# A change to a kernel

A Trainium2 kernel in raw Bass. Each change is traced through the code before it is run; then its result is given, and at the end why.

## The inputs

The reference program's inputs, by name, type and shape:

~~~text
x: float32 [4, 1024, 1024]
ctx_1024: float32 [4, 1024, 512]
L0_attn_w_qkv: float32 [1024, 3072]
L0_attn_w_out: float32 [1024, 1024]
L0_xattn_Wq: float32 [128, 512]
L0_xattn_bq: float32 [128]
L0_xattn_Wk: float32 [128, 512]
L0_xattn_bk: float32 [128]
L0_ffn_select_weight: float32 [8, 1024, 8]
L0_ffn_select_mean_diff: float32 [8, 1024]
L0_ffn_imp_center: float32 [8]
L0_ffn_imp_slope: float32 [8]
L0_ffn_lora_update: float32 [8, 1024, 8]
L0_ffn_lora_degen: float32 [8, 1024, 8]
L0_ffn_bias_w: float32 [8, 1024]
L0_ffn_debias_w: float32 [8, 1024]
~~~

## The kernel

This version passes the check below. Parts that the changes do not touch are left out, as marked.

~~~python
from contextlib import ExitStack
import concourse.bass as bass
from concourse import mybir
F32 = mybir.dt.float32
F32R = mybir.dt.float32r
BF16 = mybir.dt.bfloat16
F16 = mybir.dt.float16
I32 = mybir.dt.int32
ALU = mybir.AluOpType
ACT = mybir.ActivationFunctionType
AX_X = mybir.AxisListType.X
P = 128
BATCH, SEQ, DM = 4, 1024, 1024
HEADS, HD = 16, 64
PAIRS = HEADS // 2
TB = SEQ // P
KC = DM // P
CTX, CD = 512, 128
CC = CTX // P
CQ = SEQ // 4
EXPERTS, SEL, LOW = 8, 8, 8
FW = EXPERTS * SEL + EXPERTS * LOW + EXPERTS
GK = EXPERTS * LOW + EXPERTS
HALF = 512
EPS = 1e-5
PARTS = 4
UP_X, UP_A = 2.0 ** 10, 2.0 ** 14
NORM = 2.0 ** -24
Q_OUT = 2.0 ** -17
O_OUT = 2.0 ** -14
MASKED = -2.0 ** 110
LEAST = 2.0 ** -40
PE_BODY = """
    S2 P000+ P001+ P002+ S3 P003+ P010+ M1- S4 P011+ P012+ P013+ P100+ S5 P101+ P102+ P103+ P110+ M0 S6 WC++
    P111+ P112+ P113+ S7 P200+ P201+ P202+ P203+ P210+ P211+ P212+ S0+ S1+ P213+
"""
DVE_BODY = """
    X0 L70- L71- CL21 R0 X1 L00 L01 X2 R1 WL2+ L10 R2 X3 CL00+ L11 R3 OL1- X4 L20 L21 L30 L31 R4 CL01+
    X5 L40 L41 R5 CL10+ X6 OL0 WC++ L50 L51 R6 WL0++ CL11+ L60 L61 X7 WL1++ R7 CL20+
"""
ACT_BODY = """
# ... lines 42 to 44 left out
POOL_BODY = """
    WH2+ H00 H01 H10 H11 H20 H21 H30 H31 H40 H41 H50 H51 WH0++ H60 H61 WH1++ H70 H71
"""
SP_BODY = """
    WD2+ T0 T1 WS2+ T2 T3 T4 WD0++ T5 T6 WS0++ WS1++ WD1++ T7 V+
"""
PE_TAIL = """
# ... lines 52 to 56 left out
DVE_TAIL = """
# ... lines 58 to 66 left out
ACT_TAIL = """
# ... lines 68 to 72 left out
POOL_TAIL = """
# ... lines 74 to 78 left out
SP_TAIL = """
# ... lines 80 to 84 left out
PE_START = """
# ... lines 86 to 88 left out
DVE_START = """
# ... lines 90 to 92 left out
ACT_START = """
    AX0+ AX1+ AX2+ WN0+ AX3+ WN1+ AX4+ WN2+ AX5+ AX6+ AX7+ CH00+ CH10+ CH20+ CH01+ WN0++ WN1++ CH11+ WN2++ CH21+ WI0+++ WI1+++
"""
POOL_START = """
    AS0+ AS1+ AH0+ AS2+ AH1+ AS3+ AH2+ AS4+ AH3+ WH0+ AS5+ AH4+ WH1+ AS6+ AH5+ WH2+ AS7+ AH6+ AH7+ CF WH0++ WH1++
"""
SP_START = """
# ... lines 100 to 102 left out
ONCE = {
# ... lines 104 to 125 left out
def steps(text):
    order = []
    for word in text.split():
        name = word.rstrip("+-")
        kind = name.rstrip("0123456789")
        order.append((kind, tuple(int(c) for c in name[len(kind):]), word.count("+") - word.count("-")))
    return order
def decoder_layer(nc, x, w_qkv, w_out, ctx_t, w_ctx, b_ctx, w_ffn, v_ffn, w_up, center, slope, out):
    es = ExitStack()
    with es:
        def sem(name):
            return es.enter_context(nc.semaphore(name))
        def sems(names):
            return [sem(n) for n in names.split()]
        def sb(stack, name, shape, dt=F32):
            return stack.enter_context(nc.sbuf_tensor(name, shape, dt))
        ident = sb(es, "ident", [P, P])
        ident_bf = sb(es, "ident_bf", [P, P], BF16)
        mask_bf = sb(es, "mask_bf", [P, P], BF16)
        ffn16 = sb(es, "ffn16", [P, 2, KC, FW], F16)
        up_hi = sb(es, "up_hi", [GK, DM], F32R)
        up_lo = sb(es, "up_lo", [GK, DM], F32R)
        ffn_c = sb(es, "ffn_c", [P, FW])
        center_b = sb(es, "center_b", [P, EXPERTS])
        slope_b = sb(es, "slope_b", [P, EXPERTS])
        rank = sb(es, "rank", [P, EXPERTS])
        sizes = sb(es, "sizes", [P, 104])
        squares, power, up_w, back = sizes[:, 0:36], sizes[:, 36:63], sizes[:, 63:90], sizes[:, 90:101]
        neg_half, bias_c = sizes[:, 101:102], sizes[:, 102:104]
        c_out, c_ffn, c_ffn2 = (back[:, PAIRS + i:PAIRS + i + 1] for i in range(3))
        bn1, bn2, bn3 = (sb(es, f"bn{s}", [P, 2, 2, 6]) for s in (1, 2, 3))
        mv1, mv2, mv3 = (sb(es, f"mv{s}", [P, TB, 2]) for s in (1, 2, 3))
        ve1, ve2, ve3 = (sb(es, f"ve{s}", [P, TB]) for s in (1, 2, 3))
        rs1, rs2, rs3 = (sb(es, f"rs{s}", [P, TB]) for s in (1, 2, 3))
        sh1, sh2, sh3 = (sb(es, f"sh{s}", [P, TB]) for s in (1, 2, 3))
        peak, low, den, den_s, rden = (sb(es, n, [P, 2, 2 * TB]) for n in ("peak", "low", "den", "den_s", "rden"))
        c_peak, c_low, c_den, c_den_s, c_rden = (
# ... lines 163 to 167 left out
        o16 = r2[:, :].rearrange("p (t s k q) -> p t s k q", t=TB, s=2, k=KC)
        x1 = r2[:, :].bitcast(F32).rearrange("p (t d) -> p t d", t=TB)
        pt = r3[:, :]
        at = r3[:, :].rearrange("p (s k q) -> p s k q", s=2, k=KC)
# ... lines 172 to 180 left out
        vn = sb(es, "vn", [P, 2, 2, TB, P], F16)
        xh3 = vn[:, 1, :, :, :].rearrange("p s k d -> p s (k d)")
        probs0 = sb(es, "probs0", [P, 2 * SEQ])
        cn = xh1 = probs0[:, :].bitcast(F16).rearrange("p (s h d) -> p s h d", s=2, h=2)
        probs1 = sb(es, "probs1", [P, 2 * SEQ])
        probs = [probs0, probs1]
        pn = sb(es, "pn", [P, 2, 4 * SEQ], F16)
        xn2 = pn[:, 0, 0:2 * SEQ].bitcast(F32)
        xh2 = pn[:, 0, 2 * SEQ:4 * SEQ].rearrange("p (h d) -> p h d", h=2)
        t2 = pn[:, 1, :].rearrange("p (s h k t) -> p s h k t", s=2, h=2, k=KC)
        with ExitStack() as s1:
            sel_u = sb(s1, "sel_u", [P, EXPERTS * SEL])
            sel_sq = sb(s1, "sel_sq", [P, EXPERTS * SEL])
            g8 = sb(s1, "g8", [P, 12, EXPERTS])
            g1 = sb(s1, "g1", [P, 8])
            low_h = sb(s1, "low_h", [P, 2, GK])
            lt_hi = sb(s1, "lt_hi", [GK, P], F32R)
            lt_lo = sb(s1, "lt_lo", [GK, P], F32R)
        w_raw = sb(es, "w_raw", [P, 2, KC * P])
        x_res = w_raw
        ctx_raw = w_raw[:, :, :].rearrange("p s (c d) -> p s c d", c=CC)
        with ExitStack() as s2:
            wc_raw = sb(s2, "wc_raw", [P, 2, CC, CD])
            wc_hi = sb(s2, "wc_hi", [P, 2, CC, CD], F32R)
            wc_lo = sb(s2, "wc_lo", [P, 2, CC, CD], F32R)
        w16 = sb(es, "w16", [P, 3, 2, KC, P], F16)
        with ExitStack() as s3:
            qk_hi = sb(s3, "qk_hi", [P, 2, SEQ], F32R)
            qk_lo = sb(s3, "qk_lo", [P, 2, SEQ], F32R)
        with ExitStack() as s4:
            ffn_raw = sb(s4, "ffn_raw", [P, KC, FW])
            vec_raw = sb(s4, "vec_raw", [P, KC, 2 * EXPERTS])
            ffn_prod = sb(s4, "ffn_prod", [P, KC, FW])
            up_raw = sb(s4, "up_raw", [GK, DM])
            ones = sb(s4, "ones", [P, P])
        xn3 = sb(es, "xn3", [P, 2, DM])
        t3 = sb(es, "t3", [P, 2, 2, KC, P], F16)
        wo_raw = xn3[:, 0, :]
# ... lines 219 to 221 left out
        w_pairs = nc.dram_tensor("w_pairs", (3 * PAIRS, P, 2 * KC * P), F16).ap()
        wo_pairs = nc.dram_tensor("wo_pairs", (P, 2, KC, DM), F16).ap()
        ps_s = es.enter_context(nc.psum_tensor("ps_s", [P, 2, DM], F32))
        ps_p = es.enter_context(nc.psum_tensor("ps_p", [P, 2, HALF], F32))
        ps_o = es.enter_context(nc.psum_tensor("ps_o", [P, 2, HALF], F32))
        set_in, set_cst, set_prod, set_mm, set_free, set_split, set_hi = sems(
            "set_in set_cst set_prod set_mm set_free set_split set_hi")
        scan_in = [sem(f"scan_in{s}") for s in range(3)]
        scan_ok, own_ok, own_turn, own_step, own_up, grp_part, grp_turn, grp_step, grp_ok, up_o_ok = sems(
# ... lines 231 to 246 left out
        b_bn, b_mv, b_ve, b_rs, b_sh, b_xn, b_hi, b_lo, t2_in = sems("b_bn b_mv b_ve b_rs b_sh b_xn b_hi b_lo t2_in")
        d_bn, d_mv, d_ve, d_rs, d_sh, d_xn, d_hi, d_lo, t3_in = sems("d_bn d_mv d_ve d_rs d_sh d_xn d_hi d_lo t3_in")
        k_in, kh_ok, kl_ok, jh_ok, j_ok, g_mm, qh_ok, ql_ok = sems(
            "k_in kh_ok kl_ok jh_ok j_ok g_mm qh_ok ql_ok")
# ... lines 251 to 254 left out
        out_mm, x1_ok, xm_ok, x2_ok = sems("out_mm x1_ok xm_ok x2_ok")
        f_mm, f_step, f_z, f_e, f_w, f_g, f_x, l_turn, lt_ok, ll_ok, u_mm, y_ok, y_out = sems(
            "f_mm f_step f_z f_e f_w f_g f_x l_turn lt_ok ll_ok u_mm y_ok y_out")
        bodies = {e: steps(t) for e, t in zip("PE DVE ACT POOL SP".split(),
                                              (PE_BODY, DVE_BODY, ACT_BODY, POOL_BODY, SP_BODY))}
# ... lines 260 to 263 left out
        OF_PAIR = set("WI WN WC WD WS WH WL P CH CL V S X E H L T R M OH OL".split())
        def walk(engine, attend, rest):
            for kind, args, off in starts[engine]:
                if kind in OF_PAIR:
                    attend(kind, args, off - 1)
                else:
                    rest(kind, args, 0)
            for n in range(BATCH * PAIRS):
                b, p = divmod(n, PAIRS)
                for kind, args, off in (tails if p == PAIRS - 1 else bodies)[engine]:
                    if kind in OF_PAIR:
                        m = n + off
                        if p == 0 and off == 0 and kind in ("CH", "CL"):
                            continue
                        if m // PAIRS == b or p == PAIRS - 1 and 0 <= m < BATCH * PAIRS:
                            attend(kind, args, m)
                    elif b + off < BATCH:
                        rest(kind, args, b + off)
                    if off == 0:
                        for once, which, _ in steps(ONCE.get((engine, n, kind + "".join(map(str, args))), "")):
                            rest(once, which, n // PAIRS)
        def rows(j):
            return slice(HD * j, HD * j + HD)
        def half(h):
            return slice(h * HALF, (h + 1) * HALF)
        def block_of(t):
            return slice(t * P, (t + 1) * P)
        def scores(q):
            base = HALF * (q % 2) if q < PARTS else 0
            return slice(base, base + (q + 1) * P)
        def turn_of(n, t, h):
            return 6 * n + (3 * h + t if n == 0 else 2 * t + h)
        def proj_bank(n, t, h):
            return ps_s[:, 0, half(turn_of(n, t, h) % 2)] if n % PAIRS == 0 else ps_p[:, h, :]
        def raw(n, t):
            if n == 0 or n == 1 and t == 2:
                return first_raw[:, 3 if n else t, :]
            return w_raw[:, t, :] if t < 2 else xn3[:, 1, :]
        def x_in(T):
            return x1[:, T, :] if T < TB else c_probs[:, T % 2, :]
        def junk(n):
            return pt[:, 8 * SEQ:9 * SEQ].rearrange("p (t d) -> p t d", t=TB) if n < 2 else o16[:, :, 0, PAIRS - 1, :]
        def sum_of(n, t):
            c = 8 * t + n if n < 4 or t < 2 else 32 + n - 4
            return squares[:, c:c + 1]
        def scan_sum(e):
            c = 24 + e if e < 8 else 12 + e
            return squares[:, c:c + 1]
        def scale(n, t):
            return up_w[:, 3 * n + t:3 * n + t + 1]
        def sc(n):
            return back[:, n % PAIRS:n % PAIRS + 1]
        def ctx_bank(t):
            return ps_o[:, 1, t * CQ:(t + 1) * CQ]
        def out_bank(i):
            return ps_p[:, :, :].rearrange("p h d -> p (h d)") if i < 2 else ps_s[:, i % 2, :]
        def norm3(i):
            return xn3[:, i % 3, :] if i % 3 < 2 else w_raw[:, 1, :]
        def qk_part(n, t, s, cols):
            return qk16[n % 2][:, (2 * t + s) * SEQ + cols.start:(2 * t + s) * SEQ + cols.stop]
        def pn_part(q, j, s, width):
            at0 = (2 * j + s) * width
            return pn[:, q % 2, at0:at0 + width]
        def probs_part(q, j, width):
            return probs[q % 2][:, j * SEQ:j * SEQ + width]
        def room(q):
            g, i = divmod(q, PARTS)
            return (28 * i, 28) if g else (76 + 12 * i, 12)
        def turned(q):
            at0 = room(q)[0] * P
            return pt[:, at0:at0 + 4 * (q + 1) * P].rearrange("p (a q) -> p a q", q=P)
        def keys_of(g, j, s, kb):
            q, a = max(kb, PARTS * g), 2 * j + s
            at0, step = room(q)
            return bass.AP(pt.tensor, pt.offset + (at0 + a * (q + 1) + kb) * P,
                           [pt.ap[0], [(step + a) * P, PARTS * g + PARTS - q], [1, P]])
        def heads_out(g, s, p):
            return o16[:, PARTS * g:PARTS * g + PARTS, s, p, :]
        def heads_bank(g):
            return ps_o[:, g, :].rearrange("p (t q) -> p t q", q=P)
        with nc.Block() as block:
            @block.sync
            def _(sp):
# ... lines 347 to 386 left out
                def constants():
                    sp.dma_start(ffn_raw[:, :, :], w_ffn.rearrange("(k p) c -> p k c", p=P)).then_inc(set_in, 16)
                    sp.dma_start(vec_raw[:, :, :], v_ffn.rearrange("(k p) c -> p k c", p=P)).then_inc(set_in, 16)
                    sp.dma_start(up_raw[:, :], w_up).then_inc(set_in, 16)
                    sp.dma_start(center_b[:, :], center.broadcast_to([P, EXPERTS])).then_inc(set_in, 16)
                    sp.dma_start(slope_b[:, :], slope.broadcast_to([P, EXPERTS])).then_inc(set_in, 16)
                    sp.dma_start(bias_c[:, :], b_ctx).then_inc(set_in, 16)
                def rest(kind, a, b):
# ... lines 395 to 405 left out
                    T = TB * b + i
# ... lines 407 to 440 left out
                    elif kind == "JI":
# ... lines 442 to 445 left out
                        else:
                            sp.wait_ge(y_ok, TB * b)
                        sp.dma_start(ctx_raw[:, i % 2, :, :], ctx_t[b, :, :, i * CQ:(i + 1) * CQ]).then_inc(j_in[i % 2], 16)
                    elif kind == "RI":
# ... lines 450 to 466 left out
                    elif kind == "TT":
                        sp.wait_ge(d_lo, T + 1)
                        if i >= 2:
                            sp.wait_ge(f_mm, T - 1)
                        sp.dma_start_transpose(t3[:, i % 2, :, :, :].rearrange("p s k t -> p (s k) t"),
                                               xh3.rearrange("p s d -> p (s d)")).then_inc(t3_in, 16)
                    elif kind == "YO":
                        sp.wait_ge(y_ok, T + 1)
                        sp.dma_start(out[b, i], x1[:, i, :]).then_inc(y_out, 16)
                walk("SP", attend, rest)
                sp.wait_ge(set_in, 96)
                sp.wait_ge(y_out, 16 * TB * BATCH)
            @block.tensor
            def _(pe):
                def three(ps, lhs, rhs, ks, start=True, stop=True):
                    for k in ks:
                        (lh, ll), (rh, rl) = lhs(k), rhs(k)
                        pe.matmul(ps, lh, rh, start=start and k == ks[0], stop=False)
                        pe.matmul(ps, lh, rl, start=False, stop=False)
                        mm = pe.matmul(ps, ll, rh, start=False, stop=stop and k == ks[-1])
                    return mm
                def attend(kind, a, n):
                    b, p = divmod(n, PAIRS)
                    if kind == "P":
                        t, h, part = a
                        m = turn_of(n, t, h)
                        if part == 0:
# ... lines 494 to 505 left out
                            if p == 1 and t == 0 and b > 0:
                                pe.wait_ge(y_ok, TB * b)
                        mm = three(proj_bank(n, t, h), lambda c: (w16[:, t, 0, c, :], w16[:, t, 1, c, :]),
                                   lambda c: (xt[:, 0, c, half(h)], xt[:, 1, c, half(h)]),
# ... lines 510 to 512 left out
                    elif kind == "WC":
# ... lines 514 to 516 left out
                        if n == 0:
                            pe.wait_ge(set_cst, 2)
                        else:
                            pe.wait_ge(own_up, n)
# ... lines 521 to 573 left out
                def constants():
                    pe.wait_ge(set_prod, 1)
                    pe.wait_ge(set_cst, 1)
                    for k in range(KC):
                        mm = pe.matmul(ps_p[:, 0, 0:FW], ones[:, :], ffn_prod[:, k, :], start=k == 0, stop=k == KC - 1)
                    mm.then_inc(set_mm, 1)
                def rest(kind, a, b):
                    if kind == "SC":
                        j, = a
                        pe.wait_ge(grp_part, j + 1)
                        if j == 0:
                            pe.wait_ge(set_free, 1)
                            pe.transpose(ps_p[:, 0, 0:P], part_max[:, 0:1].broadcast_to([P, P]),
                                         ident[:, :]).then_inc(grp_turn, 1)
                        else:
                            pe.wait_ge(o_ok, 4)
                            pe.wait_ge(own_up, 4)
                            for t in range(2):
                                mm = pe.transpose(ps_o[:, 1, block_of(t)], part_max[:, 1 + t:2 + t].broadcast_to([P, P]),
                                                  ident[:, :])
                            mm.then_inc(grp_turn, 1)
                        return
# ... lines 596 to 599 left out
                    T = TB * b + i
# ... lines 601 to 610 left out
                    elif kind == "N":
# ... lines 612 to 616 left out
                        for t in range(2):
                            mm = three(ps_p[:, t, :], lambda c: (qk_hi[:, 0, block_of(i)], qk_lo[:, 0, block_of(i)]),
                                       lambda c: (qk_hi[:, 1, half(t)], qk_lo[:, 1, half(t)]), [0])
                        mm.then_inc(n_mm, 1)
# ... lines 621 to 647 left out
                                pe.wait_ge(x2_ok, T - 1)
                        mm = three(ps_s[:, i % 2, half(h)], lambda c: (t2[:, i % 2, 0, c, :], t2[:, i % 2, 1, c, :]),
                                   lambda c: (at[:, 0, c, half(h)], at[:, 1, c, half(h)]), list(range(KC)))
                        if h == 1:
                            mm.then_inc(xm_ok, 1)
                    elif kind == "F":
                        pe.wait_ge(t3_in, 16 * (T + 1))
                        if T > 0:
                            pe.wait_ge(f_g, T)
                        three(ps_o[:, 0, 0:FW], lambda c: (t3[:, i % 2, 0, c, :], t3[:, i % 2, 1, c, :]),
                              lambda c: (ffn16[:, 0, c, :], ffn16[:, 1, c, :]), list(range(KC))).then_inc(f_mm, 1)
                    elif kind == "D":
                        pe.wait_ge(f_g, T + 1)
                        if T > 0:
                            pe.wait_ge(ll_ok, T)
                        pe.transpose(ps_o[0:GK, 1, 0:P], low_h[:, i % 2, :], ident[:, :]).then_inc(l_turn, 1)
                    elif kind == "U":
                        pe.wait_ge(ll_ok, T + 1)
                        if i == 0:
                            pe.wait_ge(ce_ok, TB * (b + 1))
                        else:
                            pe.wait_ge(y_ok, T)
                        for t in range(2):
                            mm = three(ps_p[:, t, :], lambda c: (lt_hi[:, :], lt_lo[:, :]),
                                       lambda c: (up_hi[:, half(t)], up_lo[:, half(t)]), [0])
                        mm.then_inc(u_mm, 1)
                walk("PE", attend, rest)
            @block.scalar
            def _(act):
                def attend(kind, a, n):
                    b, p = divmod(n, PAIRS)
                    if kind == "CH":
# ... lines 680 to 687 left out
                        else:
                            if n > 0:
                                act.wait_ge(v_in, 16 * n)
                            to = vt16[:, 0, half(h)]
                        act.activation(to, proj_bank(n, t, h), ACT.Copy, scale=Q_OUT).then_inc(ch_ok, 1)
                    elif kind == "WI":
                        t, = a
# ... lines 695 to 719 left out
                    elif kind == "OH":
# ... lines 721 to 724 left out
                        if n == 0:
                            act.wait_ge(a_lo, TB)
                        act.activation(heads_out(g, 0, p), heads_bank(g), ACT.Copy, scale=O_OUT).then_inc(oh_ok, 1)
                def rest(kind, a, b):
                    if kind == "SN":
# ... lines 730 to 737 left out
                    T = TB * b + i
# ... lines 739 to 742 left out
                    elif kind == "KH":
                        act.wait_ge(k_in, 16 * (b + 1))
                        act.activation(wc_hi[:, :, :, :], wc_raw[:, :, :, :], ACT.Copy).then_inc(kh_ok, 1)
                    elif kind == "JH":
                        act.wait_ge(j_in[i % 2], 16 * (2 * b + i // 2 + 1))
                        if i > 0:
                            act.wait_ge(g_mm, 8 * b + 2 * i)
                        else:
                            act.wait_ge(s_ok, TB * (PAIRS * (b + 1) - 1))
                        act.activation(ctx_hi[:, :, :], ctx_raw[:, i % 2, :, :], ACT.Copy).then_inc(jh_ok, 1)
                    elif kind == "QH":
                        act.wait_ge(g_mm, 8 * b + 2 * i + 2)
# ... lines 755 to 759 left out
                    elif kind == "CE":
# ... lines 761 to 763 left out
                        else:
                            act.wait_ge(n_lo, T - 1)
                        act.activation(c_probs[:, i % 2, :], ps_p[:, :, :].rearrange("p h d -> p (h d)"), ACT.Exp,
                                       bias=c_low[:, i:i + 1], scale=1.0, accum_out=c_den[:, i:i + 1]).then_inc(ce_ok, 1)
                    elif kind == "LX":
                        act.wait_ge(b_sh, T + 1)
                        if i > 0:
                            act.wait_ge(b_lo, T)
                        else:
                            for s in range(2):
                                act.wait_ge(t_in[s], 16 * 4 * PAIRS * (b + 1))
                        act.activation(xn2, x1[:, i, :], ACT.Identity, bias=sh2[:, i:i + 1],
                                       scale=rs2[:, i:i + 1]).then_inc(b_xn, 1)
                    elif kind == "TX":
                        act.wait_ge(d_sh, T + 1)
                        if i >= 3:
                            act.wait_ge(f_x, T - 2)
                        else:
                            act.wait_ge(n_mm, TB * (b + 1))
                        act.activation(norm3(i), x1[:, i, :], ACT.Identity, bias=sh3[:, i:i + 1],
                                       scale=rs3[:, i:i + 1]).then_inc(d_xn, 1)
                    elif kind == "GE":
                        act.wait_ge(f_z, T + 1)
                        act.activation(g8[:, 5, :], g8[:, 4, :], ACT.Exp, scale=-1.0).then_inc(f_e, 1)
                    elif kind == "WHI":
                        act.wait_ge(l_turn, T + 1)
                        if T > 0:
                            act.wait_ge(u_mm, T)
                        act.activation(lt_hi[:, :], ps_o[0:GK, 1, 0:P], ACT.Copy).then_inc(lt_ok, 1)
                walk("ACT", attend, rest)
            @block.vector
            def _(dve):
                def pair_rest(to, bank, scale, rounded, ok):
                    dve.scalar_tensor_tensor(out=to, in0=bank, scalar=scale, in1=rounded, op0=ALU.mult,
                                             op1=ALU.subtract).then_inc(ok, 1)
                def stats(src, bn, mv, T, ok_bn, ok_mv):
                    for h in range(2):
                        ins = dve.bn_stats(bn[:, T % 2, h, :], src[:, half(h)])
                    ins.then_inc(ok_bn, 1)
                    dve.wait_ge(ok_bn, T + 1)
                    dve.bn_aggr(mv, bn[:, T % 2, :, :].rearrange("p h c -> p (h c)")).then_inc(ok_mv, 1)
                def attend(kind, a, n):
                    b, p = divmod(n, PAIRS)
                    if kind == "WL":
# ... lines 808 to 839 left out
                    elif kind == "R":
                        q, = a
                        Q, r = TB * n + q, slice(2 * q, 2 * q + 2)
                        dve.wait_ge(e_ok, 2 * Q + 2)
                        dve.tensor_scalar(den_s[:, n % 2, r], den[:, n % 2, r], 1.0 / UP_A, None,
                                          ALU.mult).then_inc(den_ok, 1)
                        dve.wait_ge(den_ok, Q + 1)
# ... lines 847 to 857 left out
                def powers(c, greatest, step, count):
                    w = c.stop - c.start
                    def then(ins, i):
                        ins.then_inc(step, 1)
                        dve.wait_ge(step, count + i)
# ... lines 863 to 868 left out
                    else:
                        then(dve.tensor_scalar(size[:, 0:w], whole_max[:, 0:w], LEAST, None, ALU.max), 2)
                        then(dve.tensor_scalar(power[:, c].bitcast(I32), size[:, 0:w].bitcast(I32), 0x7F800000, None,
                                               ALU.bitwise_and), 3)
                    then(dve.reciprocal(inverse[:, 0:w], power[:, c]), 4)
                def own_scales(n):
                    c = 3 * n
                    dve.wait_ge(own_turn, n + 1)
                    powers(slice(c, c + 3), (ps_o[:, 1, 0:3 * P], True), own_step, 4 * n)
                    dve.tensor_scalar(up_w[:, c:c + 3], inverse[:, :], 2.0 ** 13, None, ALU.mult)
                    dve.tensor_scalar(sc(n), power[:, c:c + 1], power[:, c + 1:c + 2], 2.0 ** -15, ALU.mult,
                                      ALU.mult)
                    dve.drain().then_inc(own_up, 1)
                    dve.wait_ge(own_up, n + 1)
                def out_sizes():
                    dve.wait_ge(own_ok, 12)
                    dve.wait_ge(scan_ok, 12)
                    dve.tensor_reduce(part_max[:, 1:3], squares[:, 16:32].rearrange("p (g i) -> p g i", i=8), AX_X,
                                      ALU.max).then_inc(grp_part, 1)
                def out_scales():
                    dve.wait_ge(grp_turn, 2)
                    powers(slice(25, 27), (ps_o[:, 1, 0:2 * P], True), grp_step, 4)
                    dve.tensor_copy(up_w[:, 25:26], inverse[:, 0:1])
                    dve.tensor_scalar(up_w[:, 26:27], inverse[:, 1:2], 2.0 ** 13, None, ALU.mult)
                    dve.tensor_scalar(c_out, power[:, 25:26], power[:, 26:27], 2.0 ** -19, ALU.mult, ALU.mult)
                    dve.drain().then_inc(grp_ok, 1)
                    dve.wait_ge(grp_ok, 2)
                def ffn_scale():
                    c = slice(24, 25)
                    dve.wait_ge(grp_turn, 1)
                    powers(c, (ps_p[:, 0, 0:P], False), grp_step, 0)
                    dve.tensor_scalar(up_w[:, c], inverse[:, 0:1], 2.0 ** 13, None, ALU.mult)
                    dve.tensor_scalar(c_ffn, power[:, c], 2.0 ** -23, None, ALU.mult)
                    dve.tensor_scalar(c_ffn2, power[:, c], -2.0 ** -22, None, ALU.mult)
                    dve.drain().then_inc(grp_ok, 1)
                    dve.wait_ge(grp_ok, 1)
                def constants():
                    dve.wait_ge(set_in, 96)
                    for lo_c, hi_c, src in ((0, 64, 0), (64, 128, EXPERTS)):
                        dve.tensor_tensor(
                            ffn_prod[:, :, lo_c:hi_c].rearrange("p k (n s) -> p k n s", s=SEL),
                            ffn_raw[:, :, lo_c:hi_c].rearrange("p k (n s) -> p k n s", s=SEL),
                            vec_raw[:, :, src:src + EXPERTS].unsqueeze(3).broadcast_to([P, KC, EXPERTS, SEL]), ALU.mult)
                    dve.tensor_tensor(ffn_prod[:, :, 128:FW], ffn_raw[:, :, 128:FW], vec_raw[:, :, 0:EXPERTS],
                                      ALU.mult).then_inc(set_prod, 1)
                    dve.tensor_reduce(part_max[:, 0:1], ffn_raw[:, :, :].rearrange("p k c -> p (k c)"), AX_X, ALU.max,
                                      apply_absolute_value=True).then_inc(grp_part, 1)
                    dve.tensor_copy(up_hi[:, :], up_raw[:, :]).then_inc(set_split, 1)
                    dve.wait_ge(set_split, 1)
                    dve.tensor_tensor(up_lo[:, :], up_raw[:, :], up_hi[:, :].bitcast(F32), ALU.subtract)
                    dve.wait_ge(set_mm, 1)
                    dve.tensor_copy(ffn_c[:, :], ps_p[:, 0, 0:FW]).then_inc(set_free, 1)
                def ffn_rest():
                    dve.wait_ge(set_hi, 1)
                    dve.scalar_tensor_tensor(out=ffn16[:, 1, :, :], in0=ffn_raw[:, :, :], scalar=up_w[:, 24:25],
                                             in1=ffn16[:, 0, :, :], op0=ALU.mult, op1=ALU.subtract)
                STEPS = 13
                def gate_step(ins, T, count):
                    ins.then_inc(f_step, 1)
                    dve.wait_ge(f_step, T * STEPS + count)
                def gate_scores(T, i):
                    ps = ps_o[:, 0, 0:FW]
                    dve.wait_ge(f_mm, T + 1)
                    gate_step(dve.scalar_tensor_tensor(out=sel_u[:, :], in0=ps[:, 0:64], scalar=c_ffn, in1=ffn_c[:, 0:64],
                                                       op0=ALU.mult, op1=ALU.subtract), T, 1)
                    dve.tensor_tensor(sel_sq[:, :], sel_u[:, :], sel_u[:, :], ALU.mult)
                    gate_step(dve.tensor_scalar(g1[:, 0:1], mv3[:, i, 1:2], float(DM) / UP_X ** 2, rs3[:, i:i + 1], ALU.mult,
                                                ALU.mult), T, 2)
                    gate_step(dve.tensor_scalar(g1[:, 1:2], g1[:, 0:1], rs3[:, i:i + 1], None, ALU.mult), T, 3)
                    dve.tensor_reduce(g8[:, 0, :], sel_sq[:, :].rearrange("p (n s) -> p n s", s=SEL), AX_X, ALU.add)
                    gate_step(dve.scalar_tensor_tensor(out=g8[:, 1, :], in0=ps[:, 128:FW], scalar=c_ffn2,
                                                       in1=ffn_c[:, 128:FW], op0=ALU.mult, op1=ALU.add), T, 4)
                    gate_step(dve.tensor_scalar(g8[:, 2, :], g8[:, 1, :], g1[:, 1:2], None, ALU.add), T, 5)
                    gate_step(dve.reciprocal(g8[:, 1, :], g8[:, 2, :]), T, 6)
                    gate_step(dve.tensor_tensor(g8[:, 3, :], g8[:, 0, :], g8[:, 1, :], ALU.mult), T, 7)
                    gate_step(dve.tensor_tensor(g8[:, 2, :], g8[:, 3, :], center_b[:, :], ALU.subtract), T, 8)
                    dve.tensor_tensor(g8[:, 4, :], g8[:, 2, :], slope_b[:, :], ALU.mult).then_inc(f_z, 1)
                    dve.scalar_tensor_tensor(out=low_h[:, i % 2, 0:64], in0=ps[:, 64:128], scalar=c_ffn, in1=ffn_c[:, 64:128],
                                             op0=ALU.mult, op1=ALU.subtract)
                def gate_choice(T, i):
                    dve.wait_ge(f_e, T + 1)
                    gate_step(dve.tensor_scalar(g8[:, 6, :], g8[:, 5, :], 1.0, None, ALU.add), T, 9)
                    gate_step(dve.reciprocal(g8[:, 7, :], g8[:, 6, :]), T, 10)
                    gate_step(dve.tensor_reduce(g1[:, 2:3], g8[:, 7, :], AX_X, ALU.max), T, 11)
                    dve.tensor_scalar(g1[:, 4:5], g1[:, 2:3], -1.0 / UP_X, 1.0 / UP_X, ALU.mult, ALU.add)
                    gate_step(dve.scalar_tensor_tensor(out=g8[:, 8, :], in0=g8[:, 7, :], scalar=g1[:, 2:3], in1=rank[:, :],
                                                       op0=ALU.is_equal, op1=ALU.mult), T, 12)
                    gate_step(dve.tensor_reduce(g1[:, 3:4], g8[:, 8, :], AX_X, ALU.max), T, 13)
                    dve.tensor_scalar(low_h[:, i % 2, 64:GK], g8[:, 8, :], g1[:, 3:4], g1[:, 2:3], ALU.is_equal,
                                      ALU.mult).then_inc(f_w, 1)
                    dve.wait_ge(f_w, T + 1)
                    lh = low_h[:, i % 2, 0:64].rearrange("p (n h) -> p n h", h=LOW)
                    dve.tensor_tensor(lh, lh, low_h[:, i % 2, 64:GK].unsqueeze(2).broadcast_to([P, EXPERTS, LOW]),
                                      ALU.mult).then_inc(f_g, 1)
                    dve.scalar_tensor_tensor(out=x1[:, i, :], in0=norm3(i), scalar=g1[:, 4:5], in1=x1[:, i, :],
                                             op0=ALU.mult, op1=ALU.add).then_inc(f_x, 1)
                def rest(kind, a, b):
                    i, = a if a else (0,)
                    T = TB * b + i
                    if kind == "SM":
                        out_sizes()
                    elif kind == "SC":
                        if i == 0:
                            ffn_scale()
                        else:
                            out_scales()
                    elif kind == "CS":
                        constants()
                    elif kind == "CF":
                        ffn_rest()
                    elif kind == "VF":
# ... lines 980 to 988 left out
                    elif kind == "AL":
                        dve.wait_ge(a_hi, T + 1)
                        dve.tensor_tensor(xh1[:, T % 2, 1, :], x_in(T), xh1[:, T % 2, 0, :],
                                          ALU.subtract).then_inc(a_lo, 1)
                    elif kind == "VL":
                        dve.wait_ge(woh_ok, i + 1)
                        pair_rest(wo16[:, i % 2, 1, :], wo_raw, up_o[:, i:i + 1], wo16[:, i % 2, 0, :], wo_ok)
                    elif kind == "KL":
                        dve.wait_ge(kh_ok, b + 1)
                        dve.tensor_tensor(wc_lo[:, :, :, :], wc_raw[:, :, :, :], wc_hi[:, :, :, :].bitcast(F32),
                                          ALU.subtract).then_inc(kl_ok, 1)
                    elif kind == "JL":
                        dve.wait_ge(jh_ok, 4 * b + i + 1)
                        dve.tensor_tensor(ctx_lo[:, :, :], ctx_raw[:, i % 2, :, :], ctx_hi[:, :, :].bitcast(F32),
                                          ALU.subtract).then_inc(j_ok, 1)
                    elif kind == "QL":
                        if b == 0 and i == 0:
# ... lines 1006 to 1008 left out
                        for t in range(2):
                            r = slice(i * CQ, (i + 1) * CQ)
                            dve.scalar_tensor_tensor(out=qk_lo[:, t, r], in0=ctx_bank(t), scalar=bias_c[:, t:t + 1],
                                                     in1=qk_hi[:, t, r].bitcast(F32), op0=ALU.add,
                                                     op1=ALU.subtract).then_inc(ql_ok, 1)
                    elif kind == "CX":
                        c = slice(i, i + 1)
                        dve.wait_ge(n_mm, T + 1)
                        dve.tensor_reduce(c_peak[:, c], ps_p[:, :, :].rearrange("p h d -> p (h d)"), AX_X,
                                          ALU.max).then_inc(n_peak, 1)
                        dve.wait_ge(n_peak, T + 1)
                        dve.tensor_scalar(c_low[:, c], c_peak[:, c], -1.0, None, ALU.mult).then_inc(n_low, 1)
                    elif kind == "CR":
                        c = slice(i, i + 1)
                        dve.wait_ge(ce_ok, T + 1)
                        dve.tensor_scalar(c_den_s[:, c], c_den[:, c], 1.0 / UP_A, None, ALU.mult).then_inc(n_den, 1)
                        dve.wait_ge(n_den, T + 1)
                        dve.reciprocal(c_rden[:, c], c_den_s[:, c]).then_inc(n_r, 1)
# ... lines 1027 to 1029 left out
                    elif kind == "RA":
                        dve.wait_ge(out_mm, T + 1)
                        dve.wait_ge(xr_in[i % 2], 16 * (T // 2 + 1))
                        dve.scalar_tensor_tensor(out=x1[:, i, :], in0=out_bank(i), scalar=c_out, in1=x_res[:, i % 2, :],
                                                 op0=ALU.mult, op1=ALU.add).then_inc(x1_ok, 1)
                    elif kind == "LB":
                        dve.wait_ge(x1_ok, T + 1)
                        stats(x1[:, i, :], bn2, mv2[:, i, :], T, b_bn, b_mv)
                    elif kind == "LL":
                        dve.wait_ge(b_hi, T + 1)
                        dve.tensor_tensor(xh2[:, 1, :], xn2, xh2[:, 0, :], ALU.subtract).then_inc(b_lo, 1)
                    elif kind == "XB":
                        dve.wait_ge(xm_ok, T + 1)
                        dve.scalar_tensor_tensor(out=x1[:, i, :], in0=ps_s[:, i % 2, :], scalar=1.0 / (UP_X * UP_A),
                                                 in1=x1[:, i, :], op0=ALU.mult, op1=ALU.add).then_inc(x2_ok, 1)
                    elif kind == "TB":
                        dve.wait_ge(x2_ok, T + 1)
                        stats(x1[:, i, :], bn3, mv3[:, i, :], T, d_bn, d_mv)
                    elif kind == "TL":
                        dve.wait_ge(d_hi, T + 1)
                        dve.tensor_tensor(xh3[:, 1, :], norm3(i), xh3[:, 0, :], ALU.subtract).then_inc(d_lo, 1)
                    elif kind == "GA":
                        gate_scores(T, i)
                    elif kind == "GB":
                        gate_choice(T, i)
                    elif kind == "WLO":
                        dve.wait_ge(lt_ok, T + 1)
                        dve.tensor_tensor(lt_lo[:, :], ps_o[0:GK, 1, 0:P], lt_hi[:, :].bitcast(F32),
                                          ALU.subtract).then_inc(ll_ok, 1)
                    elif kind == "Y":
                        dve.wait_ge(u_mm, T + 1)
                        dve.wait_ge(f_x, T + 1)
                        dve.tensor_tensor(x1[:, i, :], ps_p[:, :, :].rearrange("p h d -> p (h d)"), x1[:, i, :],
                                          ALU.add).then_inc(y_ok, 1)
                walk("DVE", attend, rest)
            @block.gpsimd
            def _(pool):
                def rounded(to, src, scale, ok):
                    pool.tensor_scalar(to, src, scale, 1.0, ALU.mult, ALU.mult).then_inc(ok, 1)
                def sigma(T, mv, ve, rs, sh, ok_mv, ok_ve, ok_rs, ok_sh):
                    pool.wait_ge(ok_mv, T + 1)
                    pool.tensor_scalar(ve, mv[:, 1:2], EPS, UP_X ** -2, ALU.add, ALU.mult).then_inc(ok_ve, 1)
                    pool.wait_ge(ok_ve, T + 1)
                    pool.tensor_tensor(rs, ve, neg_half[:, :], ALU.pow).then_inc(ok_rs, 1)
                    pool.wait_ge(ok_rs, T + 1)
                    pool.tensor_scalar(sh, mv[:, 0:1], rs, -1.0, ALU.mult, ALU.mult).then_inc(ok_sh, 1)
                def attend(kind, a, n):
                    b, p = divmod(n, PAIRS)
                    if kind == "WH":
# ... lines 1079 to 1096 left out
                def rest(kind, a, b):
                    if kind == "CF":
                        pool.wait_ge(grp_ok, 1)
                        pool.tensor_scalar(ffn16[:, 0, :, :], ffn_raw[:, :, :], up_w[:, 24:25], 1.0, ALU.mult,
                                           ALU.mult).then_inc(set_hi, 1)
                        return
                    i, = a
                    T = TB * b + i
                    if kind == "AS":
                        sigma(T, mv1[:, i, :], ve1[:, i:i + 1], rs1[:, i:i + 1], sh1[:, i:i + 1], a_mv, a_ve, a_rs, a_sh)
                    elif kind == "AH":
                        pool.wait_ge(a_xn, T + 1)
                        if T >= 2:
                            pool.wait_ge(xt_in[T % 2], 16 * (T // 2))
                        if i < 2 and b > 0:
                            for s in range(2):
                                pool.wait_ge(at_in[s], 16 * 4 * b)
                        rounded(xh1[:, T % 2, 0, :], x_in(T), 1.0, a_hi)
                    elif kind == "VH":
                        pool.wait_ge(wo_in, 16 * (i + 1))
                        pool.wait_ge(up_o_ok, i // 2 + 1)
                        if i >= 2:
                            pool.wait_ge(wo_st[i % 2], 16 * (i // 2))
                        rounded(wo16[:, i % 2, 0, :], wo_raw, up_o[:, i:i + 1], woh_ok)
                    elif kind == "CHI":
                        pool.wait_ge(n_r, T + 1)
                        if i < 2:
                            pool.wait_ge(l_ok, 2 * TB * PAIRS * (b + 1))
                        else:
                            pool.wait_ge(at_in[i % 2], 16 * (T // 2))
                        rounded(cn[:, i % 2, 0, :], c_probs[:, i % 2, :], c_rden[:, i:i + 1], n_hi)
                    elif kind == "LS":
                        sigma(T, mv2[:, i, :], ve2[:, i:i + 1], rs2[:, i:i + 1], sh2[:, i:i + 1], b_mv, b_ve, b_rs, b_sh)
                    elif kind == "LH":
                        pool.wait_ge(b_xn, T + 1)
                        if T > 0:
                            pool.wait_ge(t2_in, 16 * T)
                        rounded(xh2[:, 0, :], xn2, 1.0, b_hi)
                    elif kind == "TS":
                        sigma(T, mv3[:, i, :], ve3[:, i:i + 1], rs3[:, i:i + 1], sh3[:, i:i + 1], d_mv, d_ve, d_rs, d_sh)
                    elif kind == "TH":
                        pool.wait_ge(d_xn, T + 1)
                        if T > 0:
                            pool.wait_ge(t3_in, 16 * T)
                        rounded(xh3[:, 0, :], norm3(i), 1.0, d_hi)
                pool.memset(ones[:, :], 1.0)
                pool.memset(neg_half[:, :], -0.5)
                for n in range(EXPERTS):
                    pool.memset(rank[:, n:n + 1], float(EXPERTS - n))
                pool.memset(ident[:, :], 0.0)
                pool.memset(ident_bf[:, :], 0.0)
                pool.memset(mask_bf[:, :], 0.0)
                pool.drain().then_inc(set_cst, 1)
                pool.wait_ge(set_cst, 1)
                for m in (ident, ident_bf):
                    pool.affine_select(out=m[:, :], in_=m[:, :], compare_op=ALU.not_equal, fill=1.0,
                                       base=0, pattern=[[-1, P]], channel_multiplier=1)
                pool.affine_select(out=mask_bf[:, :], in_=mask_bf[:, :], compare_op=ALU.is_ge, fill=MASKED,
                                   base=0, pattern=[[-1, P]], channel_multiplier=1)
                pool.drain().then_inc(set_cst, 1)
                walk("POOL", attend, rest)
def kernel(x, ctx_1024, L0_attn_w_qkv, L0_attn_w_out, L0_xattn_Wq, L0_xattn_bq, L0_xattn_Wk, L0_xattn_bk,
           L0_ffn_select_weight, L0_ffn_select_mean_diff, L0_ffn_imp_center, L0_ffn_imp_slope,
           L0_ffn_lora_update, L0_ffn_lora_degen, L0_ffn_bias_w, L0_ffn_debias_w):
    import numpy as np
    import concourse.bacc as bacc
    from concourse.bass_utils import run_bass_kernel_spmd
    def by_columns(w, n):
        return np.asarray(w).transpose(1, 0, 2).reshape(DM, n)
    w = np.asarray(L0_attn_w_qkv).reshape(2, CC, P, 3, PAIRS, P).transpose(4, 3, 2, 0, 1, 5)
    arrays = {
        "x": np.asarray(x).reshape(BATCH, TB, P, DM),
        "w_qkv": w.reshape(3 * PAIRS, P, 2, CC, P),
        "w_out": np.asarray(L0_attn_w_out).reshape(KC, P, DM),
        "ctx_t": np.asarray(ctx_1024).transpose(0, 2, 1).reshape(BATCH, CC, P, SEQ).transpose(0, 2, 1, 3),
        "w_ctx": np.stack([np.asarray(m).T.reshape(CC, P, CD) for m in (L0_xattn_Wq, L0_xattn_Wk)]).transpose(2, 0, 1, 3),
# ... lines 1173 to 1175 left out
        "v_ffn": np.concatenate([np.asarray(L0_ffn_select_mean_diff).T, np.asarray(L0_ffn_debias_w).T], axis=1),
        "w_up": np.concatenate([np.asarray(L0_ffn_lora_degen).transpose(0, 2, 1).reshape(EXPERTS * LOW, DM),
                                np.asarray(L0_ffn_bias_w)], axis=0),
        "center": np.asarray(L0_ffn_imp_center).reshape(1, EXPERTS),
        "slope": np.asarray(L0_ffn_imp_slope).reshape(1, EXPERTS),
    }
    arrays = {n: np.ascontiguousarray(a) for n, a in arrays.items()}
    nc = bacc.Bacc("TRN2", target_bir_lowering=False, num_devices=1)
    args = [nc.dram_tensor(f"in_{n}", a.shape, mybir.dt.from_np(a.dtype), kind="ExternalInput").ap()
            for n, a in arrays.items()]
    out = nc.dram_tensor("out", (BATCH, TB, P, DM), F32, kind="ExternalOutput").ap()
    decoder_layer(nc, *args, out)
    result = run_bass_kernel_spmd(nc, [{f"in_{n}": a for n, a in arrays.items()}], core_ids=[0])
    return result.results[0]["out"].reshape(BATCH, SEQ, DM)
~~~

## The check

Each version is built for the chip and then run in the instruction-level simulator with its race detector on. The run must end, and the outputs must be finite and agree with the reference within bounds. A version can fail by a data race, a semaphore race, a deadlock, NaN or inf, wrong values, a read of memory that it has not written, or a refusal by the build. The simulator fills memory that was never written with NaN and refuses most reads of bytes that still belong to an earlier tile.

## Change 1, to the kernel above

~~~diff
--- before.py
+++ after.py
@@ -21,6 +21,7 @@
 EXPERTS, SEL, LOW = 8, 8, 8
 FW = EXPERTS * SEL + EXPERTS * LOW + EXPERTS
 GK = EXPERTS * LOW + EXPERTS
+GR = GK + 1
 HALF = 512
 EPS = 1e-5
 PARTS = 4
@@ -143,8 +144,8 @@
         ident_bf = sb(es, "ident_bf", [P, P], BF16)
         mask_bf = sb(es, "mask_bf", [P, P], BF16)
         ffn16 = sb(es, "ffn16", [P, 2, KC, FW], F16)
-        up_hi = sb(es, "up_hi", [GK, DM], F32R)
-        up_lo = sb(es, "up_lo", [GK, DM], F32R)
+        up_hi = sb(es, "up_hi", [GR, DM], F32R)
+        up_lo = sb(es, "up_lo", [GR, DM], F32R)
         ffn_c = sb(es, "ffn_c", [P, FW])
         center_b = sb(es, "center_b", [P, EXPERTS])
         slope_b = sb(es, "slope_b", [P, EXPERTS])
@@ -193,9 +194,9 @@
             sel_sq = sb(s1, "sel_sq", [P, EXPERTS * SEL])
             g8 = sb(s1, "g8", [P, 12, EXPERTS])
             g1 = sb(s1, "g1", [P, 8])
-            low_h = sb(s1, "low_h", [P, 2, GK])
-            lt_hi = sb(s1, "lt_hi", [GK, P], F32R)
-            lt_lo = sb(s1, "lt_lo", [GK, P], F32R)
+            low_h = sb(s1, "low_h", [P, 2, GR])
+            lt_hi = sb(s1, "lt_hi", [GR, P], F32R)
+            lt_lo = sb(s1, "lt_lo", [GR, P], F32R)
         w_raw = sb(es, "w_raw", [P, 2, KC * P])
         x_res = w_raw
         ctx_raw = w_raw[:, :, :].rearrange("p s (c d) -> p s c d", c=CC)
@@ -660,7 +661,7 @@
                         pe.wait_ge(f_g, T + 1)
                         if T > 0:
                             pe.wait_ge(ll_ok, T)
-                        pe.transpose(ps_o[0:GK, 1, 0:P], low_h[:, i % 2, :], ident[:, :]).then_inc(l_turn, 1)
+                        pe.transpose(ps_o[0:GR, 1, 0:P], low_h[:, i % 2, :], ident[:, :]).then_inc(l_turn, 1)
                     elif kind == "U":
                         pe.wait_ge(ll_ok, T + 1)
                         if i == 0:
@@ -777,7 +778,7 @@
                     elif kind == "TX":
                         act.wait_ge(d_sh, T + 1)
                         if i >= 3:
-                            act.wait_ge(f_x, T - 2)
+                            act.wait_ge(d_lo, T - 2)
                         else:
                             act.wait_ge(n_mm, TB * (b + 1))
                         act.activation(norm3(i), x1[:, i, :], ACT.Identity, bias=sh3[:, i:i + 1],
@@ -789,7 +790,7 @@
                         act.wait_ge(l_turn, T + 1)
                         if T > 0:
                             act.wait_ge(u_mm, T)
-                        act.activation(lt_hi[:, :], ps_o[0:GK, 1, 0:P], ACT.Copy).then_inc(lt_ok, 1)
+                        act.activation(lt_hi[:, :], ps_o[0:GR, 1, 0:P], ACT.Copy).then_inc(lt_ok, 1)
                 walk("ACT", attend, rest)
             @block.vector
             def _(dve):
@@ -913,9 +914,10 @@
                                       ALU.mult).then_inc(set_prod, 1)
                     dve.tensor_reduce(part_max[:, 0:1], ffn_raw[:, :, :].rearrange("p k c -> p (k c)"), AX_X, ALU.max,
                                       apply_absolute_value=True).then_inc(grp_part, 1)
-                    dve.tensor_copy(up_hi[:, :], up_raw[:, :]).then_inc(set_split, 1)
+                    dve.wait_ge(set_cst, 1)
+                    dve.tensor_copy(up_hi[0:GK, :], up_raw[:, :]).then_inc(set_split, 1)
                     dve.wait_ge(set_split, 1)
-                    dve.tensor_tensor(up_lo[:, :], up_raw[:, :], up_hi[:, :].bitcast(F32), ALU.subtract)
+                    dve.tensor_tensor(up_lo[0:GK, :], up_raw[:, :], up_hi[0:GK, :].bitcast(F32), ALU.subtract)
                     dve.wait_ge(set_mm, 1)
                     dve.tensor_copy(ffn_c[:, :], ps_p[:, 0, 0:FW]).then_inc(set_free, 1)
                 def ffn_rest():
@@ -956,12 +958,13 @@
                     gate_step(dve.tensor_reduce(g1[:, 3:4], g8[:, 8, :], AX_X, ALU.max), T, 13)
                     dve.tensor_scalar(low_h[:, i % 2, 64:GK], g8[:, 8, :], g1[:, 3:4], g1[:, 2:3], ALU.is_equal,
                                       ALU.mult).then_inc(f_w, 1)
+                    dve.tensor_scalar(low_h[:, i % 2, GK:GR], sh3[:, i:i + 1], g1[:, 4:5], None, ALU.mult)
+                    dve.tensor_scalar(ve3[:, i:i + 1], rs3[:, i:i + 1], g1[:, 4:5], 1.0, ALU.mult,
+                                      ALU.add).then_inc(f_x, 1)
                     dve.wait_ge(f_w, T + 1)
                     lh = low_h[:, i % 2, 0:64].rearrange("p (n h) -> p n h", h=LOW)
                     dve.tensor_tensor(lh, lh, low_h[:, i % 2, 64:GK].unsqueeze(2).broadcast_to([P, EXPERTS, LOW]),
                                       ALU.mult).then_inc(f_g, 1)
-                    dve.scalar_tensor_tensor(out=x1[:, i, :], in0=norm3(i), scalar=g1[:, 4:5], in1=x1[:, i, :],
-                                             op0=ALU.mult, op1=ALU.add).then_inc(f_x, 1)
                 def rest(kind, a, b):
                     i, = a if a else (0,)
                     T = TB * b + i
@@ -1054,13 +1057,14 @@
                         gate_choice(T, i)
                     elif kind == "WLO":
                         dve.wait_ge(lt_ok, T + 1)
-                        dve.tensor_tensor(lt_lo[:, :], ps_o[0:GK, 1, 0:P], lt_hi[:, :].bitcast(F32),
+                        dve.tensor_tensor(lt_lo[:, :], ps_o[0:GR, 1, 0:P], lt_hi[:, :].bitcast(F32),
                                           ALU.subtract).then_inc(ll_ok, 1)
                     elif kind == "Y":
                         dve.wait_ge(u_mm, T + 1)
                         dve.wait_ge(f_x, T + 1)
-                        dve.tensor_tensor(x1[:, i, :], ps_p[:, :, :].rearrange("p h d -> p (h d)"), x1[:, i, :],
-                                          ALU.add).then_inc(y_ok, 1)
+                        dve.scalar_tensor_tensor(out=x1[:, i, :], in0=x1[:, i, :], scalar=ve3[:, i:i + 1],
+                                                 in1=ps_p[:, :, :].rearrange("p h d -> p (h d)"), op0=ALU.mult,
+                                                 op1=ALU.add).then_inc(y_ok, 1)
                 walk("DVE", attend, rest)
             @block.gpsimd
             def _(pool):
@@ -1143,6 +1147,8 @@
                 pool.memset(neg_half[:, :], -0.5)
                 for n in range(EXPERTS):
                     pool.memset(rank[:, n:n + 1], float(EXPERTS - n))
+                pool.memset(up_hi[EXPERTS * LOW:GR, :], 1.0)
+                pool.memset(up_lo[EXPERTS * LOW:GR, :], 0.0)
                 pool.memset(ident[:, :], 0.0)
                 pool.memset(ident_bf[:, :], 0.0)
                 pool.memset(mask_bf[:, :], 0.0)
~~~

### Trace

1. The hunks in order.
 - `GR = GK + 1`: GK = 64 + 8 = 72, so GR = 73.
 - `up_hi`, `up_lo` become [73, 1024] F32R.
 - `low_h` becomes [P, 2, 73]; `lt_hi` and `lt_lo` become [73, P].
 - PE "D" transposes 73 columns into `ps_o[0:73, 1, 0:128]`.
 - ACT "TX", for i >= 3, waits on `d_lo` T-2 in place of `f_x` T-2.
 - ACT "WHI" copies 73 rows.
 - DVE `constants` adds a wait on `set_cst` 1 and restricts the split to rows 0:72.
 - `gate_choice` writes `low_h[..., 72:73]` and `ve3[:, i]`, moves the `f_x` increment there, and drops the update of `x1`.
 - "WLO" takes 73 rows; "Y" becomes x1 * ve3 + PSUM.
 - Pool adds two memsets on rows 64:73 of `up_hi` and `up_lo`.

2. Does the algebra still hold? Before, x1 became x1 + g*norm3 with norm3 = rs3*x1 + sh3, and "Y" added the matmul. The new coefficient is `rs3 * g1[4] + 1.0`, stored in `ve3[:, i]`. Column 72 of `low_h` is sh3*g. Row 72 of `up_hi` is 1.0 and of `up_lo` is 0.0. The sum is x1*(1 + g*rs) + g*sh + u, which is the old value. Units: rs3 carries UP_X, since `UP_X ** -2` scales the variance before the power -1/2, and g carries 1/UP_X, so g*rs is about (1-p)/sigma. The old "Y" added `ps_p` unscaled, so the extra row needs no scale. Equal.

3. Precision of row 72. `three` computes hi*1 + hi*0 + lo*1. `lt_lo` is PSUM minus `lt_hi`, so the split restores g*sh nearly in full, and 1.0 survives rounding to F32R. That shift is the mean over sigma times (1-p), a modest term. No large cancellation appears.

4. Who writes the rows of `up_hi` and `up_lo`? Pool: `pool.memset(up_hi[EXPERTS * LOW:GR, :], 1.0)` covers partitions 64 to 72, and the same range of `up_lo` gets 0.0. DVE then writes 0:72 of both, leaving row 72 as Pool wrote it. Rows 64 to 71 have two writers. Are they ordered? The memsets precede `pool.drain().then_inc(set_cst, 1)`, and the drain waits for the engine to go idle. DVE runs `dve.wait_ge(set_cst, 1)` before its copy. The `up_lo` subtraction is later still, behind `set_split`. The order is enforced in both buffers.

5. Can that new wait hang? Pool reaches the first drain with memsets only and no wait in front. `set_cst` counts 1 and then 2, all from Pool, and nothing clears it. PE's `wait_ge(set_cst, 1)` and 2 are unaffected. DVE has already issued `set_prod`, so PE's `constants` still gets its input. No cycle.

6. When does PE first read row 72? "U" waits for `ll_ok` from DVE, whose stream passed the `set_cst` wait long before. Pool's write therefore precedes it through set_cst, DVE, `ll_ok`. All 73 rows of `lt_hi` and `lt_lo` come from "WHI" and "WLO", which both use 0:GR.

7. Operand legality. The new memset is Pool on SBUF, starting at partition 64 with nine partitions, inside one quadrant. The output dtype is F32R; the Trainium skill does not say whether a memset takes it, though 1.0 and 0.0 are exact. This is the least certain build point. The transpose input is fp32 with 73 columns and its output has 128 free elements, so the two-byte pairing rule is not involved. The start of slot 1 moves by 292 bytes, a multiple of four. K = 73 fits the array. "Y" has one PSUM tensor input, as the Vector engine permits.

8. Space and aliasing. `up_hi` and `up_lo` keep 4096 bytes per partition, as do the two `lt` tensors at 512. `low_h` grows from 576 to 584 bytes. The s1 tensors add up to 256+256+384+32+584+512+512 = 2536 bytes. After s1 closes, `w_raw` is allocated over them. Could `low_h` or `lt_lo` now reach `w_raw[:, 1, :]`, which is `norm3` slot 2? That half starts at byte 4096, well above 2536 even with padding. Slot 2 stays clear.

9. Column 72 of `low_h`, slots T % 2. Writer: the tensor_scalar after `f_w`'s instruction, with no increment of its own. The `f_x` and then `f_g` increments come from later instructions on the same in-order Vector queue, and PE "D" waits `f_g >= T + 1`. For T=0: column 72 is written, f_x=1, wait f_w 1, f_g=1, transpose. For reuse at T=2, PE's read of T=0 precedes `l_turn` 1, `lt_ok` 1 and "WLO" 0 on DVE. The slot's columns 0:64 already need that order earlier in "GA", and column 72 is written later than they are.

10. Reads by the two new instructions. `g1[:, 4:5]` is written before step 12, and DVE then waits for steps 12 and 13, so a wait separates the pair. `sh3[:, i]` and `rs3[:, i]` come from Pool; `d_sh` leads to TX, `d_xn`, TH, `d_hi`, TL, `d_lo`, `t3_in`, "F", `f_mm`, and DVE waits on that in `gate_scores`. Ordered through the chain.

11. `ve3[:, i]` now has a second writer. Pool `sigma` writes it, waits `d_ve`, reads it for the power, and only then issues `sh` behind `d_rs`. The chain of step 10 puts DVE's write after both. In the next batch Pool rewrites it after `d_mv` at T+8, which a later DVE instruction than "Y" increments. The read in "Y" follows `dve.wait_ge(f_x, T + 1)`, and `f_x` sits on the very instruction that writes `ve3`. This closes both directions, T=0 (wait 1) and T=31 (wait 32).

12. The moved wait in "TX". `norm3` has three slots; T=3 overwrites the slot of T=0 and waits `d_lo >= 1`. Remaining readers of slot 0 are TH, which increments `d_hi`, and TL, which waits `d_hi` and increments `d_lo`. GB no longer reads `norm3`. At T=7 the wait is 5, thus TL of T=4. For b=1, i=3, T=11, the wait is 9, thus TL of T=8. The transposing DMA reads `xh3`, not `norm3`. The first three of a batch keep their `n_mm` wait.

13. Does x1 lose an order? "TX" reads `x1[:, i, :]`; its only later writer is "Y", behind `u_mm`, itself behind `d_xn` of the same T through "F" and "D". "YO" still follows `y_ok`. The old update of `x1` by GB is gone, so "Y" reads what "XB" wrote, behind `x2_ok` waited on in "TB".

14. Left-out SP and other lines of `rest` may wait on `f_x` or `y_ok` before reusing `xn3` or `w_raw`. `f_x` still follows `f_mm` of its T, which follows `d_lo`, so either count still covers every reader of `norm3`. The counts stay at one per T. The hidden tail orders are unchanged by the diff.

15. PSUM banks. The transpose into `ps_o` bank 1 gains one partition in an already used quadrant; "WHI" and "WLO" are ordered by `l_turn` and `lt_ok`, and the next transpose by `ll_ok`. "Y" reads `ps_p` after `u_mm`; the next "U" waits `y_ok`. No new pairing arises.

16. Weighing. No race, hang or wrong term has been found. The riskiest new access is DVE's write to `ve3` with its read in "Y", closed by `dve.wait_ge(f_x, T + 1)`; next is the two-writer range of `up_hi`, closed by `dve.wait_ge(set_cst, 1)`. The residual doubt is the F32R memset at build. The forecast is a pass.

Verdict before the run: it passes the check (chance of passing: 86 in 100).

### Result

The version was refused by the build.

~~~text
AssertionError: memset: ap has dtype dt.float32r, which MEMSET cannot write (the compiler back end fails NEFF generation with NCC_IXCG864, an ISA check); memset a float32 bitcast of the access pattern instead, ap.bitcast(dt.float32), which fills it with the constant's float32 bits (a float32r matmul truncates the low 12 mantissa bits of whatever the tile holds)
  line 1193, in kernel: decoder_layer(nc, *args, out)
  line 1069, in decoder_layer: @block.gpsimd
  line 1150, in _: pool.memset(up_hi[EXPERTS * LOW:GR, :], 1.0)
~~~

## Trying a fix

Step 7 named this build point. The message rejects `pool.memset(up_hi[EXPERTS * LOW:GR, :], 1.0)` at line 1150 because its operand is `dt.float32r`; the following `up_lo` memset repeats the slip. Both new fills need float32 views of the same bytes, leaving the matmul operands F32R.

~~~diff
--- before.py
+++ after.py
@@ -1148,6 +1148,6 @@
                 for n in range(EXPERTS):
                     pool.memset(rank[:, n:n + 1], float(EXPERTS - n))
-                pool.memset(up_hi[EXPERTS * LOW:GR, :], 1.0)
-                pool.memset(up_lo[EXPERTS * LOW:GR, :], 0.0)
+                pool.memset(up_hi[EXPERTS * LOW:GR, :].bitcast(F32), 1.0)
+                pool.memset(up_lo[EXPERTS * LOW:GR, :].bitcast(F32), 0.0)
                 pool.memset(ident[:, :], 0.0)
                 pool.memset(ident_bf[:, :], 0.0)
~~~

Both fills become float32 writes to unchanged addresses. The low 12 mantissa bits of 1.0 and 0.0 are zero, so the float32r matmul loses nothing. No count, wait or allocation changes, and `set_cst` still orders rows 64 to 71 before the Vector writes. The build stopped early, so a race or a left-out reuse of shared memory could still appear; that leaves moderate doubt. Chance of passing: 86 in 100.

The patched version failed with a data race.

~~~text
RaceCondition: Serialization hazard (Pool instruction with Q7 core 4 writing SBUF partitions 64-79 then Pool instruction with Q7 core 0 writing SBUF partitions 64-79): the earlier instruction is Pool instruction #14 and engine Pool is only synchronized with Pool instructions through #4 when the current instruction issues; two Q7 cores both reading, or both writing, the same 16 SBUF partitions at the same time can corrupt data and hang the Pool engine (seen on trn2 hardware). Make the Pool engine wait for the earlier instruction's completion before it issues the current one.
Earlier instruction:
I-27032 :  PL Memset out=[dt.float32@rank_set+7:[[8, 128], [1, 1]]] mode=Const constant=1065353216 
Current instruction:
I-27033 :  PL Memset out=[dt.float32@up_hi_set+65536:[[1024, 9], [1, 1024]]] mode=Const constant=1065353216 
~~~

### A second try, on top of the first

The first fault is gone: both bitcasts passed the build, and a Pool race it hid now shows. The earlier instruction, #14, is the last `rank` fill, n = 7 with value 1.0; it starts at partition 0, so core 4 writes partitions 64-79. The current one, the change's `up_hi` fill, starts at `EXPERTS * LOW` = 64, where Pool counts its cores afresh: core 0 takes that group. No wait separates them, Pool being synchronized only through #4. The `up_lo` fill has the same start, and the `ident` fill after it returns the group to core 4. A repair needs completion waits on both sides, or one core mapping; an explicit drain serves in place of a wait. Filling both tensors from partition 0 gives the mapping without moving a `set_cst` count; the Vector split then overwrites rows 0 to 71.

~~~diff
--- before.py
+++ after.py
@@ -1148,6 +1148,6 @@
                 for n in range(EXPERTS):
                     pool.memset(rank[:, n:n + 1], float(EXPERTS - n))
-                pool.memset(up_hi[EXPERTS * LOW:GR, :].bitcast(F32), 1.0)
-                pool.memset(up_lo[EXPERTS * LOW:GR, :].bitcast(F32), 0.0)
+                pool.memset(up_hi[:, :].bitcast(F32), 1.0)
+                pool.memset(up_lo[:, :].bitcast(F32), 0.0)
                 pool.memset(ident[:, :], 0.0)
                 pool.memset(ident_bf[:, :], 0.0)
~~~

With every fill starting at partition 0, core 4 alone serves partitions 64-79 from `rank` through `ident`, so the hazard and its two neighbours close. Rows 0 to 63 gain a second writer, but the drain raises `set_cst` after both fills and the Vector split waits for it. Row 72 keeps 1.0 and 0.0; no count or allocation moves. Later hazards, hidden because the run stopped here, are the remaining doubt. Chance of passing: 86 in 100.

The patched version passed the check.

The pass confirms both cures: float32 views for the fills, and one core mapping across them. The patch cures the fault for the check, adds no wait and keeps the change; it gives up narrow fills, as the Vector split overwrites rows 0 to 71. "A repair needs completion waits on both sides, or one core mapping" omits a third way: taking the fills off Pool. The patched version was not run on a chip.

## Why change 1 failed

The message sets the first rule: MEMSET cannot write a `float32r` access pattern; the printed Pool fills of the first kernel are F32 or BF16.

The second: consecutive Pool instructions are no barrier between Q7 cores, as the Trainium skill's GPSIMD page states, and cores count from the operand's start partition. Those fills all start at partition 0, which protected them before the change.

On a chip. The build refuses this version, so no program exists and nothing reaches a chip.

The trace in hindsight. Step 7 met the deciding line of the build and left it open, resting on "1.0 and 0.0 are exact". Exact values say nothing about whether the instruction may write that dtype. Step 16 kept it as a residual doubt and forecast a pass.

The printed code gave a warning. No printed memset of the first kernel targets an F32R tensor. Its printed F32R tensors are filled by converting or computing instructions such as `dve.tensor_copy(up_hi[:, :], up_raw[:, :])`, and arithmetic reads them back as `.bitcast(F32)`. The refusal itself rests on a builder rule that the code does not print.

The trace missed the second fault. Step 4 asks only whether Pool's fills are ordered before the Vector writes, which holds, and step 5's wait count holds too. Neither asks how the fills stand to the Pool instructions beside them. Step 7 notes the start at partition 64, but tests it for the quadrant alone and not for which Q7 core serves the rows. Hence step 16 found no race although one was there. Its ranking of the riskiest new accesses, `ve3` first and the two-writer range of `up_hi` next, is false too: the pair that the detector reported, the `rank` and `up_hi` fills on Pool, is not in it.

The recounts in steps 8 and 12 come out right. Step 7 has one number wrong: the start of slot 1 of `low_h` moves by 4 bytes, from 288 to 292, not by 292 bytes; it remains a multiple of four, so nothing follows from the slip.

To carry over. When a change adds a memset, look up the target's declared dtype: a `float32r` target is refused, and a float32 bitcast of it is accepted. When it adds a Pool compute instruction, a memset or another, look up its start partition as well: a start that differs from the neighbouring Pool instructions can put two Q7 cores on the same 16 partitions unless a completion wait or an explicit drain separates them.
